# A change to a kernel

A Trainium2 kernel in raw Bass. Each change is traced through the code before it is run; then its result is given, and at the end why.

## The inputs

From the reference program:

~~~python
kernel_name = 'mk_xattn_ffn_d2_seqx_r4_8f97bb'
~~~

The reference program's inputs, by name, type and shape:

~~~text
x: float32 [32, 128, 256]
ctx_1024: float32 [32, 128, 256]
itok_BxS2_0_31: int32 [32, 128]
mask_BxS2_ff1: float32 [32, 128]
L0_xattn_Wq: float32 [256, 256]
L0_xattn_bq: float32 [256]
L0_xattn_Wk: float32 [256, 256]
L0_xattn_bk: float32 [256]
L0_xattn_Wv: float32 [256, 256]
L0_xattn_bv: float32 [256]
L0_xattn_Wo: float32 [256, 256]
L0_xattn_bo: float32 [256]
L0_ffn_router_w: float32 [8, 256]
L0_ffn_w1: float32 [8, 1024, 256]
L0_ffn_w2: float32 [8, 256, 1024]
L0_ffn_expert_scale: float32 [8]
L1_xattn_Wq_c: float32 [256, 256]
L1_xattn_bq_c: float32 [256]
L1_xattn_Wk_s: float32 [256, 256]
L1_xattn_bk_s: float32 [256]
L1_xattn_Wv_s: float32 [256, 256]
L1_xattn_bv_s: float32 [256]
L1_xattn_Wq_s: float32 [256, 256]
L1_xattn_bq_s: float32 [256]
L1_xattn_Wk_c: float32 [256, 256]
L1_xattn_bk_c: float32 [256]
L1_xattn_Wv_c: float32 [256, 256]
L1_xattn_bv_c: float32 [256]
L1_xattn_Wg: float32 [256, 512]
L1_xattn_bg: float32 [256]
L1_ffn_Wg: float32 [256, 8]
L1_ffn_bg: float32 [8]
L1_ffn_W1: float32 [8, 256, 1024]
L1_ffn_W2: float32 [8, 256, 1024]
L1_ffn_W3: float32 [8, 1024, 256]
~~~

## The kernel

This version passes the check below. Parts that the changes do not touch are left out, as marked.

~~~python
from contextlib import ExitStack
import concourse.bass as bass
import concourse.mybir as mybir
ALU = mybir.AluOpType
ACT = mybir.ActivationFunctionType
AX = mybir.AxisListType
F32, F16, I32, U32 = mybir.dt.float32, mybir.dt.float16, mybir.dt.int32, mybir.dt.uint32
P = 128
NB = 32
D = 256
DC = D // P
HEADS, HD = 16, 16
# ... lines 13 to 15 left out
F = 1024
# ... lines 17 to 25 left out
CAP = int(T / E * 1.25)
SPARE1 = E * CAP
CBLK = CAP // P
X_SCALE, W_SCALE, H_SCALE = 64.0, 1024.0, 64.0
M_SCALE = 16.0
# ... lines 31 to 35 left out
def build(nc, a, out):
    with ExitStack() as ctx:
        SHARED, WEIGHTS, WORK = 14 * 1024, E * CH0 * 2 * F * 2, 67424
        map_begin = (nc.sbuf_base + 31) // 32 * 32
        nc.bump_sbuf(SHARED + WEIGHTS + WORK)
        def region(at, size):
            end = [map_begin + at, map_begin + at + size]
            def place(name, shape, dt=F32):
                n = 2 if dt == F16 else 4
                for k in shape[1:]:
                    n *= k
                t = nc.alloc_sbuf_tensor_at(name, shape, dt, offset=end[0])
                end[0] += (n + 31) // 32 * 32
                assert end[0] <= end[1], (name, end)
                return t
            return place
        sb = region(0, SHARED)
        owned = []
        def sem(name):
            s = nc.alloc_semaphore(name=name)
            owned.append(s)
            return s
        psem = sem
# ... lines 59 to 70 left out
        regions = sb("region", [P, 2, E])
# ... lines 72 to 75 left out
        ctxT = sb("ctxT", [P, 2, DC, P])
# ... lines 77 to 79 left out
        psum = ctx.enter_context(nc.psum_tensor("psum", [P, 8, 512], F32))
# ... lines 81 to 95 left out
        s_const = sem("const_loaded")
# ... lines 97 to 103 left out
        def ctx_tile(b):
            t = a["ctxT"][b:b + 1] if isinstance(b, int) else a["ctxT"][bass.ds(b, 1)]
            return t.rearrange("a p c t -> (a p) c t")
# ... lines 107 to 109 left out
        def due(v):
            return not isinstance(v, int) or v > 0
# ... lines 112 to 117 left out
        def load_sems(name):
            return [sem(f"{name}_p{i}") for i in range(2)]
# ... lines 120 to 126 left out
        a_left, a_cleared = sem("a_left"), sem("a_cleared")
        scat = [sem(f"a_scat{i}") for i in range(4)]
        x3_st, row_st = load_sems("x3_st"), sem("row_st")
# ... lines 130 to 136 left out
        f_ld, turn_done, turn_out, col_done, col_out, fold_done, fold_out = sem("f_load"), *(psem(f"f_{n}") for n in (
            "turn", "turno", "col", "colo", "fold", "foldo"))
        kept = len(owned)
        SC = D ** -0.5
        flat = lambda t: t[:, :, :].rearrange("p c d -> p (c d)")
        bqc, bks, bqs, bkc = (score_b[:, i, :] for i in range(len(BN)))
        mc, ms = score_w["Wq_c"], score_w["Wq_s"]
# ... lines 144 to 179 left out
        def fold_act(act):
            act.wait_ge(col_done, 1)
            act.activation(bm[:, :, :].rearrange("p d c -> p (d c)"), psum[:, 2, 0:4], ACT.Copy, scale=SC)
            act.activation(consts[:, :], psum[:, 2, 4:10], ACT.Copy, scale=SC).then_inc(col_out, 1)
# ... lines 184 to 186 left out
        def first_attention():
            work = region(SHARED + WEIGHTS, A_WORK)
            stage = work("stage", [P, 2, F])
            def sa(name, shape, dt=F32):
                return work(name, shape, dt)
            NR, SB = 4, 3
# ... lines 193 to 203 left out
            DIG = 8
            NC = DIG + 3
# ... lines 206 to 236 left out
            kv_const, q_const, a_const = sem("kv_const"), sem("q_const"), sem("a_const")
            made, ident_ready, fill_ready, sel_steps, sel_ready, qb_ready = (psem(n) for n in (
                "made", "ident_ready", "fill_ready", "sel_steps", "sel_ready", "qb_ready"))
            bo_done, bo_ready, code_steps, code_ready, code_st, code_ld = (
                psem("bo_done"), psem("bo_ready"), psem("code_steps"), psem("code_ready"), sem("code_st"), load_sems("code_ld"))
            row_ld, rowf_ready, rowt_done, col_ready = sem("row_ld"), psem("rowf_ready"), psem("rowt_done"), psem("col_ready")
            x_ld, ctx_ld, mask_ld = [sem(f"x_ld{i}") for i in range(4)], load_sems("ctx_ld"), load_sems("mask_ld")
            x1_st, xs_st, stage_ld = load_sems("x1_st"), load_sems("xs_st"), load_sems("stage_ld")
# ... lines 245 to 251 left out
            s_done = [psem(f"s_done{i}") for i in range(NR)]
# ... lines 253 to 255 left out
            pv_done = [psem(f"pv_done{i}") for i in range(4)]
# ... lines 257 to 292 left out
            def nth(b):
                return 16 * (b // 2 + 1)
            def a_sync(sp):
                def load_x(b):
                    if inside(b):
# ... lines 298 to 301 left out
                        sp.dma_start(x8[:, b % 8, :], tile(a["x"], b)).then_inc(x_ld[b % 4], 16)
                def load_ctx(b):
                    if inside(b):
                        if due(b - 1):
                            sp.wait_ge(kv_done, b - 1)
                        sp.dma_start(ctxT[:, b % 2, :, :], ctx_tile(b)).then_inc(ctx_ld[b % 2], 16)
# ... lines 308 to 371 left out
                for p in range(2):
                    sp.wait_ge(x1_st[p], nth(NB - 2 + p))
                    sp.wait_ge(xs_st[p], nth(NB - 2 + p))
# ... lines 375 to 485 left out
            def a_act(act):
# ... lines 487 to 496 left out
                def normalise_x(b):
                    if inside(b):
                        act.wait_ge(n1_rstd, 3 * b + 3)
                        act.wait_ge(x_ld[b % 4], 16 * (b // 4 + 1))
                        if due(b):
                            act.wait_ge(xt_done, b)
                        act.activation(xn[:, :], x8[:, b % 8, :], ACT.Identity, bias=rstd1[:, b % 2, 1:2],
                                       scale=rstd1[:, b % 2, 0:1]).then_inc(xn_ready, 1)
# ... lines 505 to 549 left out
                def expo(b, r):
                    if inside(b):
# ... lines 552 to 554 left out
                        if due(b):
                            for j in range(4):
                                act.wait_ge(pv_done[j], b)
                        act.activation(pT[:, r, :, :].rearrange("p j q -> p (j q)"), psum[:, SB + r, :], ACT.Exp,
                                       bias=amc[:, b:b + 1]).then_inc(exp_done[r], 1)
                def pvT_out(b):
                    if inside(b):
                        for j in range(4):
                            act.wait_ge(pv_done[j], b + 1)
# ... lines 564 to 572 left out
                def high(b):
                    if inside(b):
                        act.wait_ge(stage_ld[b % 2], nth(b))
                        act.activation(piece(arena, b, 0), stage[:, b % 2, :], ACT.Copy, scale=W_SCALE).then_inc(stage_hi, 1)
                def normalise_x1(b):
                    if inside(b):
# ... lines 579 to 581 left out
                        if due(b - 1):
                            act.wait_ge(xs_st[p], nth(b - 2))
                            act.wait_ge(x2t_done, b - 1)
                        act.activation(xn2[:, p, :], xnew[:, p, :], ACT.Identity, bias=rstd2[:, p, 1:2],
                                       scale=rstd2[:, p, 0:1]).then_inc(xn2_ready, 1)
# ... lines 587 to 628 left out
            def a_pe(pe):
# ... lines 630 to 639 left out
                def scores(b):
                    if inside(b):
# ... lines 642 to 649 left out
                        for c in range(DC):
                            for e in range(2):
                                for r in range(NR):
# ... lines 653 to 656 left out
                                    if j == HB - 1:
                                        i.then_inc(s_done[r], 1)
# ... lines 659 to 682 left out
                def values(b):
                    if inside(b):
# ... lines 685 to 687 left out
                        for h in range(HEADS):
# ... lines 689 to 691 left out
                            if t == 3:
                                i.then_inc(pv_done[j], 1)
# ... lines 694 to 727 left out
                def project_kv(b):
                    if inside(b):
                        pe.wait_ge(ctx_ld[b % 2], nth(b))
# ... lines 731 to 744 left out
                        for c in range(DC):
                            i = pe.matmul(psum[:, 1, 256:512], ctxT[:, b % 2, c, :], wv[:, c, :], start=(c == 0), stop=(c == DC - 1))
# ... lines 747 to 827 left out
            def a_dve(dve, tables):
# ... lines 829 to 836 left out
                def stats1(b):
                    if inside(b):
                        dve.wait_ge(x_ld[b % 4], 16 * (b // 4 + 1))
# ... lines 840 to 846 left out
                def residual(b):
                    if inside(b):
# ... lines 849 to 851 left out
                        if due(b - 1):
                            dve.wait_ge(x1_st[p], nth(b - 2))
# ... lines 854 to 871 left out
                def maxima(b):
                    if inside(b):
                        if due(b):
                            dve.wait_ge(m_ready, b)
                        for r in range(NR):
                            dve.wait_ge(s_done[r], b + 1)
# ... lines 878 to 903 left out
                def low(b):
                    if inside(b):
                        dve.wait_ge(stage_hi, b + 1)
                        dve.scalar_tensor_tensor(out=piece(arena, b, 1), in0=stage[:, b % 2, :], scalar=W_SCALE,
# ... lines 908 to 1056 left out
        def first_experts():
            work = region(SHARED + WEIGHTS, STAGED + 41 * 1024)
            stage = work("b_tables", [P, 2, F])
            def sa(name, shape, dt=F32):
                return work("b_" + name, shape, dt)
# ... lines 1062 to 1068 left out
            NX, NT = 6, 4
# ... lines 1070 to 1073 left out
            xT = sa("xT", [P, NT, 2, DC, P], F16)
# ... lines 1075 to 1080 left out
            g_ld, i_ld = [sem(f"b_gather{i}") for i in range(NX)], [sem(f"b_ids{i}") for i in range(NX)]
            xT_ld = [sem(f"b_xT{i}") for i in range(NT)]
            hT_ld, y_st = load_sems("b_hT"), load_sems("b_store")
            hT_high, xT_high = sem("b_hT_high"), sem("b_xT_high")
            xhi_ready, xlo_ready, up_done, silu_done, hi_done, lo_done, down_done, y_ready = (psem(f"b_{n}") for n in (
                "xhi", "xlo", "up", "silu", "hi", "lo", "down", "y"))
            def nth(j, n=2):
                return 16 * (j // n + 1)
            def inside(j):
                return 0 <= j < N_B
            def b_pool(pool, clear, scaled):
                def load_ids(j):
                    if inside(j):
                        if j == FIRST:
                            pool.wait_ge(t_ready, 2)
                        if due(j - NX + 1):
                            pool.wait_ge(g_ld[j % NX], nth(j - NX, NX))
                        pool.indirect_dma_start(gi[:, j % NX, :], None, ids[0], bass.IndirectOffsetOnAxis(ap=ypos[:, j:j + 1], axis=0)
                                                ).then_inc(i_ld[j % NX], 16)
                def gather(j):
                    if inside(j):
# ... lines 1102 to 1104 left out
                        pool.wait_ge(i_ld[j % NX], nth(j, NX))
# ... lines 1106 to 1117 left out
                scaled(pool)
                for p in range(2):
                    pool.wait_ge(y_st[p], nth(N_B - 2 + (N_B + p) % 2))
# ... lines 1121 to 1175 left out
            def b_dve(dve):
                def low_x(j):
                    if inside(j):
                        p = j % NT
                        dve.wait_ge(xhi_ready, j + 1)
                        dve.scalar_tensor_tensor(out=x16[:, p, 1, :], in0=xg[:, j % NX, :], scalar=X_SCALE, in1=x16[:, p, 0, :],
# ... lines 1182 to 1194 left out
            def b_act(act, load_weights):
                def high_x(j):
                    if inside(j):
                        p = j % NT
                        act.wait_ge(g_ld[j % NX], nth(j, NX))
                        if due(j - NT + 1):
                            act.wait_ge(xT_ld[p], nth(j - NT, NT))
                        if j == NT:
                            act.wait_ge(xT_high, 16)
                        act.activation(x16[:, p, 0, :], xg[:, j % NX, :], ACT.Copy, scale=X_SCALE).then_inc(xhi_ready, 1)
                def silu(j):
                    if inside(j):
# ... lines 1207 to 1209 left out
                        for half in range(2):
                            act.wait_ge(up_done, 2 * j + half + 1)
                            act.activation(hid[:, p, half * 512:(half + 1) * 512], psum[:, 1 + 2 * p + half, :], ACT.Silu,
                                           scale=1.0 / (X_SCALE * W_SCALE)).then_inc(silu_done, 1)
                        act.wait_ge(silu_done, 2 * j + 2)
                        if due(j - 1):
                            act.wait_ge(hT_ld[p], nth(j - 2))
                        if j == 2:
                            act.wait_ge(hT_high, 16)
                        act.activation(h16[:, p, 0, :], hid[:, p, :], ACT.Copy, scale=H_SCALE).then_inc(hi_done, 1)
                def y_out(j):
                    if inside(j):
                        p = j % 2
                        act.wait_ge(down_done, j + 1)
                        if due(j - 1):
                            act.wait_ge(y_st[p], nth(j - 2))
                        act.activation(ys[:, p, :], psum[:, 6 + p, 0:D], ACT.Copy, scale=1.0 / (H_SCALE * W_SCALE)).then_inc(y_ready, 1)
                act.activation(hid[:, 0, 0:1], xn2T[:, 0, 0:1], ACT.Silu)
                for j in range(-4, N_B + 2):
# ... lines 1229 to 1231 left out
                    if j >= 14:
                        load_weights(act, j - 14)
            def b_pe(pe):
# ... lines 1235 to 1238 left out
                def up(j):
                    if inside(j):
# ... lines 1241 to 1246 left out
                        else:
                            pe.wait_ge(xT_ld[j % NT], nth(j, NT))
                        if due(j - 1):
                            pe.wait_ge(silu_done, 2 * (j - 1))
                        for half in range(2):
# ... lines 1252 to 1254 left out
                            for n, (px, pw, c) in enumerate(terms):
                                if j == 0 and half == 0 and n == 2 * DC:
                                    pe.wait_ge(xT_ld[0], 16)
                                i = pe.matmul(psum[:, 1 + 2 * p + half, :], xT[:, j % NT, px, c, :], weights(e, c, pw, half * 512, 512),
                                              start=(n == 0), stop=(n == len(terms) - 1))
                            i.then_inc(up_done, 1)
                def down(j):
                    if inside(j):
# ... lines 1263 to 1266 left out
                        else:
                            pe.wait_ge(hT_ld[p], nth(j))
# ... lines 1269 to 1277 left out
                                          start=(n == 0), stop=(n == len(terms) - 1))
                        i.then_inc(down_done, 1)
# ... lines 1280 to 1286 stand in the diff
                        if j == 0:
                            sp.wait_ge(xhi_ready, 1)
                            sp.dma_start_transpose(xT[:, 0, 0, :, :], x16[:, 0, 0, :]).then_inc(xT_high, 16)
                            sp.wait_ge(xlo_ready, 1)
                            sp.dma_start_transpose(xT[:, 0, 1, :, :], x16[:, 0, 1, :]).then_inc(xT_ld[0], 16)
                            return
                        sp.wait_ge(xlo_ready, j + 1)
                        if due(j - NT + 1):
                            sp.wait_ge(up_done, 2 * (j - NT + 1))
                        sp.dma_start_transpose(xT[:, p, :, :, :].rearrange("p h c t -> p (h c) t"),
                                               x16[:, p, :, :].rearrange("p h d -> p (h d)")).then_inc(xT_ld[p], 16)
                def transpose_h(j):
                    if inside(j):
                        p = j % 2
                        if j == 0:
                            sp.wait_ge(hi_done, 1)
                            sp.dma_start_transpose(hT[:, 0, 0, :, :], h16[:, 0, 0, :]).then_inc(hT_high, 16)
                            sp.wait_ge(lo_done, 1)
                            sp.dma_start_transpose(hT[:, 0, 1, :, :], h16[:, 0, 1, :]).then_inc(hT_ld[0], 16)
                            return
                        sp.wait_ge(lo_done, j + 1)
                        if due(j - 1):
                            sp.wait_ge(down_done, j - 1)
                        sp.dma_start_transpose(hT[:, p, :, :, :].rearrange("p h c t -> p (h c) t"),
                                               h16[:, p, :, :].rearrange("p h f -> p (h f)")).then_inc(hT_ld[p], 16)
                def store(j):
                    if inside(j):
                        sp.wait_ge(y_ready, j + 1)
                        sp.dma_start(tile(ys_d, j), ys[:, j % 2, :]).then_inc(y_st[j % 2], 16)
                for j in range(-3, N_B + 2):
                    transpose_h(j)
                    store(j - 2)
# ... lines 1319 to 1324 stand in the diff
        def second_attention():
            early, in_tables = region(SHARED + WEIGHTS + STAGED + 41 * 1024, A_WORK - STAGED - 41 * 1024), region(SHARED + WEIGHTS, STAGED)
            work = region(SHARED, 44 * 1024)
            def sa(name, shape, dt=F32):
                return work("c_" + name, shape, dt)
            def se(name, shape, dt=F32):
                return (in_tables if name in ("wg", "bv", "Wv_high") else early)("c_" + name, shape, dt)
            x6 = se("x6", [P, 6, D])
            wvc, wvs = se("Wv_c", [P, DC, D + 1]), se("Wv_s", [P, DC, D + 1])
            wg = se("wg", [P, 2 * DC, D])
            bg = se("bg", [P, DC])
            bv = se("bv", [P, 2, D + 1])
# ... lines 1337 to 1341 left out
            NY = 4
# ... lines 1343 to 1350 stand in the diff
            pr = sa("pr", [P, 2, P])
            prT = sa("prT", [P, 2, P])
# ... lines 1353 to 1361 left out
            gcum, gat = sa("gcum", [P, RG, E]), sa("gat", [P, RG, E])
# ... lines 1363 to 1369 stand in the diff
            ts_done, tc_done, ts_out, tc_out, vs_done, vc_done, vs_ready, vc_ready = (psem(f"c_{n}") for n in (
                "tsp", "tcp", "tso", "tco", "vsp", "vcp", "vs", "vc"))
            s_done, m_steps, m_ready, e_done, p_steps, p_ready, tp_done, pT_ready = (psem(f"c_{n}") for n in (
                "s", "ms", "m", "e", "ps", "p", "tp", "pT"))
            pv_done, both_ready, gate_done, th_ready, r_steps, r_ready, back_done, x3_ready = (psem(f"c_{n}") for n in (
# ... lines 1375 to 1393 left out
            def nth(b, n=2):
                return 16 * (b // n + 1)
            NL = 7
            def load_weights(eng, i):
                loads_ = [(wvc[:, :, 0:D], a["L1_Wv_c"]), (wvs[:, :, 0:D], a["L1_Wv_s"])]
                loads_ += [(wg[:, :, :], a["L1_Wg"]), (wr[:, :, :], a["L1_router"])]
                loads_ += [(bg[:, :], a["L1_bg"])]
                loads_ += [(bv[:, d, 0:D], a[f"L1_{n}"].partition_broadcast(P)) for d, n in enumerate(("bvc", "bvs"))]
# ... lines 1402 to 1406 left out
            def scaled(pool):
                pool.wait_ge(c_const, 16 * NL)
                pool.wait_ge(col_out, 1)
                for k, wt in enumerate((wvc, wvs)):
                    pool.tensor_copy(wt[:, :, D:D + 1].rearrange("p c a -> p (c a)"), consts[:, 2 * k:2 * k + 2])
                pool.tensor_copy(bv[:, :, D:D + 1].rearrange("p d a -> p (d a)"), consts[:, 4:6])
                pool.tensor_copy(gi[:, :, :], slots[:, :, :])
                pool.tensor_scalar(bg[:, :], bg[:, :], 0.5, None, ALU.mult).then_inc(c_cast, 1)
            def load_x1(sp, b):
                if inside(b):
                    if due(b - 5):
                        sp.wait_ge(x3_ready, b - 5)
# ... lines 1419 to 1432 stand in the diff
                        sp.wait_ge(x3_ready, b + 1)
# ... lines 1434 to 1439 left out
                for b in range(NB + 2):
# ... lines 1441 to 1447 stand in the diff
                    sp.wait_ge(x3_st[p], nth(NB - 2 + p))
                    sp.wait_ge(xs_st[p], nth(NB - 2 + p))
                for p in range(NS):
                    sp.wait_ge(scat[p], scattered(len(GROUPS) - NS + (p - len(GROUPS)) % NS))
            def c_pool(pool):
                bound = pool.to_reg(SPARE1 - 1)
                def gather(b):
                    if inside(b):
                        if b == 0:
                            pool.wait_ge(c_cast, 1)
                        if due(b - NY + 1):
                            pool.wait_ge(x2_ready, b - NY + 1)
                        for k in range(2):
                            pool.indirect_dma_start(yg[:, b % NY, k, :], None, ys_d, bass.IndirectOffsetOnAxis(ap=gi[:, b, k:k + 1], axis=0)
                                                    ).then_inc(yg_ld[b % NY], 16)
# ... lines 1463 to 1514 left out
                for p in range(2):
                    pool.wait_ge(x3_st[p], nth(NB - 2 + p))
                    pool.wait_ge(xs_st[p], nth(NB - 2 + p))
                for p in range(NS):
                    pool.wait_ge(scat[p], scattered(len(GROUPS) - NS + (p - len(GROUPS)) % NS))
            def c_act(act):
# ... lines 1521 to 1524 left out
                def normalise_x(b):
                    if inside(b):
# ... lines 1527 to 1529 left out
                        act.activation(xn[:, :], x6[:, b % 6, :], ACT.Identity, bias=rstd1[:, b % 2, 1:2], scale=rstd1[:, b % 2, 0:1]).then_inc(xn_ready, 1)
                def xnT_out(b):
                    if inside(b):
                        act.wait_ge(xt_done, b + 1)
                        if due(b - 1):
                            act.wait_ge(s_done, b - 1)
# ... lines 1536 to 1554 stand in the diff
                        if due(b):
                            act.wait_ge(p_ready, b)
# ... lines 1557 to 1560 left out
                def pT_out(b):
                    if inside(b):
                        act.wait_ge(tp_done, b + 1)
                        if due(b):
                            act.wait_ge(pv_done, b)
                        act.activation(prT[:, :, :].rearrange("p d k -> p (d k)"), psum[:, 4, 0:2 * P], ACT.Copy).then_inc(pT_ready, 1)
                def both_out(b):
                    if inside(b):
                        act.wait_ge(pv_done, b + 1)
# ... lines 1570 to 1572 left out
                def gate(b):
                    if inside(b):
# ... lines 1575 to 1577 left out
                        for c in range(DC):
                            i = act.activation(th[:, b % 2, c, :], psum[:, 6, c * P:(c + 1) * P], ACT.Tanh, bias=bg[:, c:c + 1], scale=0.5)
                        i.then_inc(th_ready, 1)
                def normalise_x3(b):
                    if inside(b):
                        p = b % 2
                        act.wait_ge(n2_rstd, 3 * b + 3)
                        if due(b - 1):
                            act.wait_ge(xs_st[p], nth(b - 2))
                            act.wait_ge(x2t_done, b - 1)
                        act.activation(xn2[:, p, :], xnew[:, p, :], ACT.Identity, bias=rstd2[:, p, 1:2],
                                       scale=rstd2[:, p, 0:1]).then_inc(xn2_ready, 1)
# ... lines 1590 to 1595 left out
                def second_exp(g):
                    n = GROUPS[g][1]
                    act.wait_ge(d_ready, g + 1)
# ... lines 1599 to 1607 stand in the diff
                for b in range(NB + 3):
# ... lines 1609 to 1615 stand in the diff
                    rows_out(b + 1)
                    pT_out(b)
# ... lines 1618 to 1620 left out
            def c_pe(pe):
# ... lines 1622 to 1624 left out
                def project(wt, src, at):
                    for o in range(DC):
                        for c in range(DC):
                            i = pe.matmul(psum[:, 0, at + o * P:at + (o + 1) * P], wt[:, c, o * P:(o + 1) * P], src[:, c, :],
                                          start=(c == 0), stop=(c == DC - 1))
                    return i
                def project_v(wt, src, bank):
                    for c in range(DC):
                        i = pe.matmul(psum[:, bank, 0:D + 1], src[:, c, :], wt[:, c, :], start=(c == 0), stop=(c == DC - 1))
# ... lines 1634 to 1646 stand in the diff
                        if due(b):
                            pe.wait_ge(xnT_ready, b)
# ... lines 1649 to 1653 left out
                def from_rows(b):
                    if inside(b):
# ... lines 1656 to 1662 stand in the diff
                                              start=(k == 0), stop=(k == len(parts) - 1))
                        i.then_inc(tc_done, 1)
# ... lines 1665 to 1669 left out
                def scores(b):
                    if inside(b):
                        pe.wait_ge(ts_out, b + 1)
                        if due(b):
                            pe.wait_ge(e_done, b)
# ... lines 1675 to 1684 stand in the diff
                        pe.wait_ge(p_ready, b + 1)
                        pe.wait_ge(xnT_ready, min(b + 2, NB))
# ... lines 1687 to 1689 left out
                def values(b):
                    if inside(b):
                        pe.wait_ge(pT_ready, b + 1)
                        pe.wait_ge(vs_ready, b + 1)
                        pe.wait_ge(vc_ready, b + 1)
                        if due(b):
                            pe.wait_ge(both_ready, b)
# ... lines 1697 to 1703 stand in the diff
                        pe.wait_ge(both_ready, b + 1)
                        if due(b):
# ... lines 1706 to 1747 left out
                        i = pe.matmul(psum[:, 7, tot:tot + E], ones16[:, :], ghots16[:, j, :], start=(j == 0), stop=(j == n - 1))
                    i.then_inc(cnt_done, 1)
# ... lines 1750 to 1756 stand in the diff
                for b in range(NB + 3):
# ... lines 1758 to 1764 stand in the diff
                    transpose_p(b)
                    logits(b - 2)
# ... lines 1767 to 1769 left out
            def c_dve(dve):
# ... lines 1771 to 1773 left out
                def add_experts(b):
                    if inside(b):
                        x, rw = x6[:, b % 6, :], routew[:, b, :]
                        dve.wait_ge(yg_ld[b % NY], 2 * nth(b, NY))
                        dve.wait_ge(x_ld[b % 6], nth(b, 6))
                        if due(b - 1):
                            dve.wait_ge(n1_rstd, 3 * (b - 1))
                        dve.scalar_tensor_tensor(out=ytmp[:, :], in0=yg[:, b % NY, 0, :], scalar=rw[:, 0:1], in1=x,
                                                 op0=ALU.mult, op1=ALU.add).then_inc(x2_steps, 1)
                        dve.wait_ge(x2_steps, 2 * b + 1)
                        dve.scalar_tensor_tensor(out=x, in0=yg[:, b % NY, 1, :], scalar=rw[:, 1:2], in1=ytmp[:, :],
# ... lines 1785 to 1787 left out
                        dve.wait_ge(x2_steps, 2 * b + 2)
                        dve.bn_aggr(mv1[:, b % 2, :], st1[:, :]).then_inc(n1_stat, 1)
# ... lines 1790 to 1796 stand in the diff
                        dve.wait_ge(m_steps, 2 * b + 2)
                        dve.tensor_tensor(mneg[:, :], q, mtop[:, :], ALU.subtract).then_inc(m_ready, 1)
# ... lines 1799 to 1822 left out
                def residual(b):
                    if inside(b):
                        p = b % 2
                        dve.wait_ge(back_done, b + 1)
                        if due(b - 1):
                            dve.wait_ge(x3_st[p], nth(b - 2))
# ... lines 1829 to 1835 left out
                        dve.bn_aggr(mv2[:, p, :], st2[:, :]).then_inc(n2_stat, 1)
# ... lines 1837 to 1849 stand in the diff
                        dve.wait_ge(x_high, b + 1)
# ... lines 1851 to 1853 left out
                        dve.scalar_tensor_tensor(out=x16[:, b % 2, 1, :, :], in0=xT[:, b % 2, :, :], scalar=X_SCALE, in1=x16[:, b % 2, 0, :, :],
                                                 op0=ALU.mult, op1=ALU.subtract).then_inc(x_low, 1)
                def split_weights():
                    dve.wait_ge(fold_out, 2)
                    dve.tensor_scalar(mcs[:, 0, :, :], mc[:, :, :], M_SCALE, None, ALU.mult).then_inc(w_split, 1)
                    dve.tensor_scalar(wvh[:, :, :], wvc[:, :, :], W_SCALE, None, ALU.mult).then_inc(w_split, 1)
                    dve.wait_ge(w_split, 2)
                    dve.scalar_tensor_tensor(out=mcs[:, 1, :, :], in0=mc[:, :, :], scalar=M_SCALE, in1=mcs[:, 0, :, :],
                                             op0=ALU.mult, op1=ALU.subtract).then_inc(w_split, 1)
                    dve.wait_ge(w_split, 3)
                    dve.scalar_tensor_tensor(out=wvl, in0=wvc[:, :, :], scalar=W_SCALE, in1=wvh[:, :, :],
# ... lines 1865 to 1892 left out
                def weights_out(g):
# ... lines 1894 to 1899 left out
                    dve.tensor_scalar(gz[:, 0:n], ge[:, 0:n], 1.0, H_SCALE * W_SCALE, ALU.add, ALU.mult).then_inc(w_steps, 1)
# ... lines 1901 to 1915 left out
                def slots_out(g):
# ... lines 1917 to 1930 left out
                    if due(g - NS + 1):
# ... lines 1932 to 1939 stand in the diff
                for b in range(NB + 3):
# ... lines 1941 to 1945 left out
                    if g is not None:
# ... lines 1947 to 1953 stand in the diff
                    top(b - 2)
                    if last_of(b - 2) is not None:
                        hots(last_of(b - 2))
# ... lines 1957 to 1963 stand in the diff
        RING = 4
        assert NQ + CBLK == 8 and PIECES[-1][1] == P
        def second_experts():
            work = region(SHARED + 44 * 1024, WEIGHTS - 44 * 1024)
            def sa(name, shape, dt=F32):
                return work("d_" + name, shape, dt)
# ... lines 1970 to 1972 left out
            xT = sa("xT", [P, 2, 2, DC, CAP], F16)
# ... lines 1974 to 1979 left out
            d_ids, d_idx, w_ld = load_sems("d_ids"), psem("d_idx"), load_sems("d_weights")
            g_ld = [[sem(f"d_gather{p}_{k}") for k in range(CBLK)] for p in range(2)]
            row_ld, d_clear = sem("d_row_load"), psem("d_clear")
# ... lines 1983 to 1997 left out
            def load_weights(sp, u, fc):
# ... lines 1999 to 2002 left out
            def first_weights(sp):
                for u in range(2):
                    load_weights(sp, u, u)
            def d_sync(sp):
# ... lines 2007 to 2009 left out
                def body(e, p):
                    for fc in range(FC):
                        load_weights(sp, e * FC + fc + 4, fc)
                for u in range(2, 4):
                    load_weights(sp, u, u)
# ... lines 2015 to 2055 left out
            def d_pe(pe):
# ... lines 2057 to 2063 left out
                def up(e, p, fc, q):
# ... lines 2065 to 2072 left out
                    for m in range(2):
                        terms = [(c, px, pw) for c in range(DC) for px, pw in ((0, 0), (1, 0), (0, 1))]
                        for k, (c, px, pw) in enumerate(terms):
                            col = (m * DC + c) * P
                            i = pe.matmul(psum[:, q, m * n:(m + 1) * n], w16[:, fc % RING, pw, col:col + P], xT[:, p, px, c, at:at + n],
# ... lines 2078 to 2130 left out
            def d_act(act):
                def high_w(u, fc):
                    if is_unit(u):
# ... lines 2134 to 2136 left out
                        act.activation(w16[:, fc % RING, 0, :], wst[:, fc % 2, :], ACT.Copy, scale=W_SCALE).then_inc(whi, 1)
                def high_x(e, p, k):
                    act.wait_ge(tx_done, CBLK * e + k + 1)
                    act.activation(xT[:, p, 0, :, k * P:(k + 1) * P], turned(e, k).rearrange("p (c t) -> p c t", c=DC),
                                   ACT.Copy, scale=X_SCALE).then_inc(xhi, 1)
                def silu(u, fc, q):
# ... lines 2143 to 2146 left out
                    act.activation(sg[:, fc % 2, at:at + n], psum[:, q, 0:n], ACT.Silu, scale=1.0 / (X_SCALE * W_SCALE)).then_inc(silu_done, 1)
# ... lines 2148 to 2182 left out
            def d_dve(dve):
                def low_w(u, fc):
                    if is_unit(u):
                        dve.wait_ge(whi, u + 1)
                        dve.scalar_tensor_tensor(out=w16[:, fc % RING, 1, :], in0=wst[:, fc % 2, :], scalar=W_SCALE, in1=w16[:, fc % RING, 0, :],
                                                 op0=ALU.mult, op1=ALU.subtract).then_inc(wlo, 1)
                def low_x(e, p, k):
                    dve.wait_ge(xhi, CBLK * e + k + 1)
                    dve.scalar_tensor_tensor(out=xT[:, p, 1, :, k * P:(k + 1) * P],
                                             in0=turned(e, k).rearrange("p (c t) -> p c t", c=DC),
                                             scalar=X_SCALE, in1=xT[:, p, 0, :, k * P:(k + 1) * P],
                                             op0=ALU.mult, op1=ALU.subtract).then_inc(xlo, 1)
                def hidden(u, fc, q):
# ... lines 2196 to 2199 left out
                    dve.scalar_tensor_tensor(out=hf[:, fc % 2, at:at + n], in0=psum[:, q, n:2 * n], scalar=H_SCALE / (X_SCALE * W_SCALE),
# ... lines 2201 to 2253 left out
        a_sync, a_pool, a_act, a_pe, a_dve, a_clear = first_attention()
        a_sems = owned[kept:]
# ... lines 2256 to 2268 stand in the diff
            def _(pool):
                a_pool(pool)
                b_pool(pool, a_clear, c_scaled)
                c_pool(pool)
                d_pool(pool)
            @block.scalar
            def _(act):
                a_act(act)
                fold_act(act)
                b_act(act, c_weights)
                c_act(act)
                d_act(act)
            @block.tensor
            def _(pe):
# ... lines 2283 to 2285 left out
                c_pe(pe)
                d_pe(pe)
            @block.vector
            def _(dve):
                a_dve(dve, tables)
                b_dve(dve)
                c_dve(dve)
                d_dve(dve)
def kernel(**inputs):
# ... lines 2295 to 2310 left out
    arrays = {
        "x": g["x"].reshape(T, D),
        "ctxT": g["ctx_1024"].transpose(0, 2, 1).reshape(NB, DC, P, P).transpose(0, 2, 1, 3),
# ... lines 2314 to 2334 left out
~~~

## The check

Each version is built for the chip and then run in the instruction-level simulator with its race detector on. The run must end, and the outputs must be finite and agree with the reference within bounds. A version can fail by a data race, a semaphore race, a deadlock, NaN or inf, wrong values, a read of memory that it has not written, or a refusal by the build. The simulator fills memory that was never written with NaN and refuses most reads of bytes that still belong to an earlier tile.

## Change 1, to the kernel above

~~~diff
--- before.py
+++ after.py
@@ -1280,7 +1280,7 @@
                 for j in range(-1, N_B + 1):
                     up(j + 1)
                     down(j - 1)
-            def b_sync(sp, first_rows):
+            def b_sync(sp, first_rows, first_ctx):
                 def transpose_x(j):
                     if inside(j):
                         p = j % NT
@@ -1319,6 +1319,7 @@
                     transpose_x(j + 3)
                     if j == N_B - 4:
                         first_rows(sp)
+                first_ctx(sp)
                 for p in range(2):
                     sp.wait_ge(y_st[p], nth(N_B - 2 + (N_B + p) % 2))
             return b_sync, b_pool, b_act, b_pe, b_dve, tables
@@ -1343,8 +1344,14 @@
             yg = sa("yg", [P, NY, 2, D])
             ytmp = sa("ytmp", [P, D])
             xT = sa("xT", [P, 2, DC, P])
-            tcT, tsT = sa("tcT", [P, 2, DC, P]), sa("tsT", [P, 2, DC, P])
-            va = sa("va", [P, 2, 2, D + 1])
+            tcT = sa("tcT", [P, 2, DC, P])
+            CA = 5
+            NC = CA + 1
+            tsT = sa("tsT", [P, NC, DC, P])
+            late = region(SHARED + WEIGHTS - 20480, 20480)
+            more_ctx = late("c_more_ctx", [P, NC - 2, DC, P])
+            ctx_at = [ctxT[:, i, :, :] for i in range(2)] + [more_ctx[:, i, :, :] for i in range(NC - 2)]
+            va = late("c_va", [P, NC, 2, D + 1])
             mtop, mneg = sa("mtop", [P, 2]), sa("mneg", [P, 2])
             ex = sa("ex", [P, 2, P])
             rsum, rinv = sa("rsum", [P, 2]), sa("rinv", [P, 2])
@@ -1363,7 +1370,7 @@
             gslot = sa("gslot", [P, RG * 2])
             gsidx, gsidw = sa("gsidx", [P, NS, RG * 2], U32), sa("gsidw", [P, NS, RG * 2, 2], I32)
             c_const, c_cast = sem("c_const"), psem("c_cast")
-            yg_ld, x_ld, ctx_ld = [sem(f"c_gather{i}") for i in range(NY)], [sem(f"c_row{i}") for i in range(6)], load_sems("c_ctx")
+            yg_ld, x_ld, ctx_ld = [sem(f"c_gather{i}") for i in range(NY)], [sem(f"c_row{i}") for i in range(6)], [sem(f"c_ctx{i}") for i in range(3)]
             xs_st, scat = load_sems("c_xs_st"), [sem(f"c_scat{i}") for i in range(NS)]
             x2_steps, x2_ready, n1_stat, n1_rstd, xn_ready, xt_done, xnT_ready = (psem(f"c_{n}") for n in (
                 "x2s", "x2", "n1stat", "n1rstd", "xn", "xt", "xnT"))
@@ -1419,14 +1426,19 @@
                     sp.dma_start(x6[:, b % 6, :], tile(x1, b)).then_inc(x_ld[b % 6], 16)
             def load_ctx(sp, b):
                 if inside(b):
-                    if due(b - 1):
-                        sp.wait_ge(s_done, b - 1)
-                    sp.dma_start(ctxT[:, b % 2, :, :], ctx_tile(b)).then_inc(ctx_ld[b % 2], 16)
+                    if due(b - CA):
+                        sp.wait_ge(s_done, b - CA)
+                    if due(b - 2):
+                        sp.wait_ge(ctx_ld[b % 3], nth(b - 3, 3))
+                    sp.dma_start(ctx_at[b % NC], ctx_tile(b)).then_inc(ctx_ld[b % 3], 16)
             def first_rows(sp):
                 sp.wait_ge(a_cleared, 1)
                 for b in range(2):
                     load_ctx(sp, b)
                     load_x1(sp, b)
+            def first_ctx(sp):
+                for b in range(2, NC):
+                    load_ctx(sp, b)
             def c_sync(sp, first_weights):
                 def store(b):
                     if inside(b):
@@ -1441,7 +1453,7 @@
                     if b == NB:
                         first_weights(sp)
                     load_x1(sp, b + 3)
-                    load_ctx(sp, b + 2)
+                    load_ctx(sp, b + NC)
                     store_n(b - 2)
                     store(b - 1)
                 for p in range(2):
@@ -1536,19 +1548,19 @@
                             act.wait_ge(vc_done, b - 1)
                         act.activation(x16[:, b % 2, 0, :, :].rearrange("p c t -> p (c t)"), psum[:, 4, D:2 * D], ACT.Copy, scale=X_SCALE).then_inc(x_high, 1)
                         act.activation(xT[:, b % 2, :, :].rearrange("p c t -> p (c t)"), psum[:, 4, D:2 * D], ACT.Copy).then_inc(xnT_ready, 1)
-                def turned_out(b, d, t, done, ready, scale):
+                def turned_out(b, d, t, n, done, ready, scale):
                     if inside(b):
                         act.wait_ge(done, b + 1)
-                        if due(b - 1):
-                            act.wait_ge(s_done, b - 1)
+                        if due(b - n + 1):
+                            act.wait_ge(s_done, b - n + 1)
                         for c in range(DC):
-                            i = act.activation(t[:, b % 2, c, :], psum[:, 0, d * D + c * P:d * D + (c + 1) * P], ACT.Identity,
+                            i = act.activation(t[:, b % n, c, :], psum[:, 0, d * D + c * P:d * D + (c + 1) * P], ACT.Identity,
                                                bias=bm[:, d, c:c + 1], scale=scale)
                         i.then_inc(ready, 1)
                 def ctx_out(b):
-                    turned_out(b, 0, tsT, ts_done, ts_out, SC)
+                    turned_out(b, 0, tsT, NC, ts_done, ts_out, SC)
                 def rows_out(b):
-                    turned_out(b, 1, tcT, tc_done, tc_out, SC / (X_SCALE * M_SCALE))
+                    turned_out(b, 1, tcT, 2, tc_done, tc_out, SC / (X_SCALE * M_SCALE))
                 def expo(b):
                     if inside(b):
                         act.wait_ge(m_ready, b + 1)
@@ -1599,9 +1611,10 @@
                     if due(g):
                         act.wait_ge(w_ready, g)
                     act.activation(ge[:, 0:n], gd[:, 0:n], ACT.Exp).then_inc(ge_ready, 1)
+                for b in range(CA):
+                    ctx_out(b)
                 normalise_x(0)
                 xnT_out(0)
-                ctx_out(0)
                 normalise_x(1)
                 rows_out(0)
                 xnT_out(1)
@@ -1609,7 +1622,7 @@
                     if last_of(b - 3) is not None:
                         second_exp(last_of(b - 3))
                     expo(b)
-                    ctx_out(b + 1)
+                    ctx_out(b + CA)
                     normalise_x3(b - 2)
                     gate(b - 1)
                     x2T_out(b - 2)
@@ -1634,13 +1647,13 @@
                     return i
                 def from_ctx(b):
                     if inside(b):
-                        pe.wait_ge(ctx_ld[b % 2], nth(b))
-                        if due(b):
-                            pe.wait_ge(tc_out, b)
-                        project(ms, ctxT[:, b % 2, :, :], 0).then_inc(ts_done, 1)
+                        pe.wait_ge(ctx_ld[b % 3], nth(b, 3))
+                        if due(b):
+                            pe.wait_ge(ts_out, b)
+                        project(ms, ctx_at[b % NC], 0).then_inc(ts_done, 1)
                         if due(b):
                             pe.wait_ge(vs_ready, b)
-                        project_v(wvs, ctxT[:, b % 2, :, :], 2).then_inc(vs_done, 1)
+                        project_v(wvs, ctx_at[b % NC], 2).then_inc(vs_done, 1)
                 def transpose_x(b):
                     if inside(b):
                         pe.wait_ge(xn_ready, b + 1)
@@ -1656,7 +1669,7 @@
                         p, parts = b % 2, [(c, px, pw) for c in range(DC) for px, pw in ((0, 0), (0, 1), (1, 0))]
                         pe.wait_ge(x_high, b + 1)
                         pe.wait_ge(x_low, b + 1)
-                        pe.wait_ge(ts_out, b + 1)
+                        pe.wait_ge(ts_out, min(b + CA, NB))
                         for o in range(DC):
                             for k, (c, px, pw) in enumerate(parts):
                                 i = pe.matmul(psum[:, 0, D + o * P:D + (o + 1) * P], mcs[:, pw, c, o * P:(o + 1) * P], x16[:, p, px, c, :],
@@ -1675,10 +1688,10 @@
                         if due(b - 2):
                             pe.wait_ge(x2T_ready, b - 2)
                         for c in range(DC):
-                            pe.matmul(psum[:, 3, P:2 * P], tsT[:, b % 2, c, :], xT[:, b % 2, c, :], start=(c == 0), stop=(c == DC - 1))
+                            pe.matmul(psum[:, 3, P:2 * P], tsT[:, b % NC, c, :], xT[:, b % 2, c, :], start=(c == 0), stop=(c == DC - 1))
                         pe.wait_ge(tc_out, b + 1)
                         for c in range(DC):
-                            i = pe.matmul(psum[:, 3, 0:P], tcT[:, b % 2, c, :], ctxT[:, b % 2, c, :], start=(c == 0), stop=(c == DC - 1))
+                            i = pe.matmul(psum[:, 3, 0:P], tcT[:, b % 2, c, :], ctx_at[b % NC][:, c, :], start=(c == 0), stop=(c == DC - 1))
                         i.then_inc(s_done, 1)
                 def transpose_p(b):
                     if inside(b):
@@ -1697,7 +1710,7 @@
                         for d in range(2):
                             for c in range(DC):
                                 at = (d * DC + c) * P
-                                i = pe.matmul(psum[:, 5, at:at + P], va[:, b % 2, 1 - d, c * P:(c + 1) * P], prT[:, d, :], start=True, stop=True)
+                                i = pe.matmul(psum[:, 5, at:at + P], va[:, b % NC, 1 - d, c * P:(c + 1) * P], prT[:, d, :], start=True, stop=True)
                         i.then_inc(pv_done, 1)
                 def gate(b):
                     if inside(b):
@@ -1750,7 +1763,8 @@
                 pe.wait_ge(fold_out, 2)
                 pe.wait_ge(col_out, 1)
                 pe.wait_ge(w_split, 4)
-                from_ctx(0)
+                for b in range(CA):
+                    from_ctx(b)
                 transpose_x(0)
                 from_rows(0)
                 transpose_x(1)
@@ -1758,7 +1772,7 @@
                     scores(b)
                     if last_of(b - 3) is not None:
                         count(last_of(b - 3))
-                    from_ctx(b + 1)
+                    from_ctx(b + CA)
                     gate(b - 1)
                     transpose_x3(b - 2)
                     from_rows(b + 1)
@@ -1790,7 +1804,7 @@
                 def softmax(b):
                     if inside(b):
                         dve.wait_ge(s_done, b + 1)
-                        q = va[:, b % 2, :, D:D + 1].rearrange("p d a -> p (d a)")
+                        q = va[:, b % NC, :, D:D + 1].rearrange("p d a -> p (d a)")
                         dve.tensor_reduce(mtop[:, :], psum[:, 3, 0:2 * P].rearrange("p (d k) -> p d k", d=2), AX.X, ALU.max).then_inc(m_steps, 1)
                         dve.wait_ge(m_steps, 2 * b + 1)
                         dve.tensor_tensor(mtop[:, :], mtop[:, :], q, ALU.add).then_inc(m_steps, 1)
@@ -1837,13 +1851,13 @@
                 def vs_out(b):
                     if inside(b):
                         dve.wait_ge(vs_done, b + 1)
-                        if due(b - 1):
-                            dve.wait_ge(pv_done, b - 1)
-                        dve.tensor_tensor(va[:, b % 2, 1, :], psum[:, 2, 0:D + 1], bv[:, 1, :], ALU.add).then_inc(vs_ready, 1)
+                        if due(b - CA):
+                            dve.wait_ge(pv_done, b - CA)
+                        dve.tensor_tensor(va[:, b % NC, 1, :], psum[:, 2, 0:D + 1], bv[:, 1, :], ALU.add).then_inc(vs_ready, 1)
                 def vc_out(b):
                     if inside(b):
                         dve.wait_ge(vc_done, b + 1)
-                        dve.scalar_tensor_tensor(out=va[:, b % 2, 0, :], in0=psum[:, 1, 0:D + 1], scalar=1.0 / (X_SCALE * W_SCALE), in1=bv[:, 0, :],
+                        dve.scalar_tensor_tensor(out=va[:, b % NC, 0, :], in0=psum[:, 1, 0:D + 1], scalar=1.0 / (X_SCALE * W_SCALE), in1=bv[:, 0, :],
                                                  op0=ALU.mult, op1=ALU.add).then_inc(vc_ready, 1)
                 def low_rows(b):
                     if inside(b):
@@ -1932,8 +1946,10 @@
                         dve.wait_ge(scat[g % NS], scattered(g - NS))
                     dve.tensor_copy(gsidx[:, g % NS, 0:2 * n], gslot[:, 0:2 * n]).then_inc(slot_ready, 1)
                 split_weights()
+                for b in range(CA - 1):
+                    vs_out(b)
                 add_experts(0)
-                vs_out(0)
+                vs_out(CA - 1)
                 add_experts(1)
                 low_rows(0)
                 vc_out(0)
@@ -1947,7 +1963,7 @@
                         weights_out(g)
                         places(g)
                     mix(b - 1)
-                    vs_out(b + 1)
+                    vs_out(b + CA)
                     vc_out(b + 1)
                     if g is not None and last_of(b - 2) is not None:
                         slots_out(g)
@@ -1957,7 +1973,7 @@
                     elif g is not None:
                         slots_out(g)
                     residual(b - 1)
-            return c_sync, c_pool, c_act, c_pe, c_dve, load_weights, scaled, first_rows
+            return c_sync, c_pool, c_act, c_pe, c_dve, load_weights, scaled, first_rows, first_ctx
         PIECES = [(at, min(2 * P, CAP - at)) for at in range(0, CAP, 2 * P)]
         NQ = len(PIECES)
         UW = 2 * DC * P + D
@@ -2256,13 +2272,13 @@
         b_sync, b_pool, b_act, b_pe, b_dve, tables = first_experts()
         for s in a_sems:
             nc.release_semaphore(s)
-        c_sync, c_pool, c_act, c_pe, c_dve, c_weights, c_scaled, c_first_rows = second_attention()
+        c_sync, c_pool, c_act, c_pe, c_dve, c_weights, c_scaled, c_first_rows, c_first_ctx = second_attention()
         d_sync, d_pool, d_act, d_pe, d_dve, d_first_weights = second_experts()
         with nc.Block() as block:
             @block.sync
             def _(sp):
                 a_sync(sp)
-                b_sync(sp, c_first_rows)
+                b_sync(sp, c_first_rows, c_first_ctx)
                 c_sync(sp, d_first_weights)
                 d_sync(sp)
             @block.gpsimd
~~~

### Trace

1. The hunks in order.
- `b_sync` takes `first_ctx` and calls it after its loop, before the `y_st` waits.
- `tsT` grows from 2 to `NC` = 6 slots. `va` moves to a new region `late` with 6 slots. `more_ctx` adds 4 context slots, and `ctx_at` joins them to the two of `ctxT`.
- `ctx_ld` becomes 3 semaphores.
- `load_ctx` reuses slots at `b % NC`, with a new wait on its own semaphore. `first_ctx` loads contexts 2..5, and the loop loads `b + NC`.
- `turned_out` takes a depth `n`; `ctx_out` uses 6 and `rows_out` uses 2. ACT runs `ctx_out` 0..4 first, then `ctx_out(b + CA)`.
- PE: `from_ctx` waits `ts_out` instead of `tc_out` (bank 0), `from_rows` waits `ts_out` at `min(b + CA, NB)`, the operands are re-slotted, and the prologue runs `from_ctx` 0..4.
- DVE: `softmax`, `vs_out` and `vc_out` are re-slotted. `vs_out` 0..3 runs before `add_experts(0)`, and `vs_out(4)` after it.
- The return tuple and the call sites carry `first_ctx`.

2. Space. A `tsT` slot is 2·128·4 = 1024 B, so `tsT` goes from 2048 to 6144 (+4096). The old `va` was 2·2·257·4 = 4112, padded to 4128, and leaves `work`. The 44 KiB region shrinks by 32 B. In `late`, `more_ctx` is 4·1024 = 4096 and `va` is 6·2·257·4 = 12336, padded to 12352. The sum is 16448 of 20480, so the assert in `place` holds, and the total bump is unchanged.

3. What else owns the bytes of `late`? They are the tail of the expert weight arena, which PE reads through `weights(...)` in the first experts. `first_ctx` starts with `load_ctx(2)`: `due(-3)` and `due(0)` are false, so that DMA has no wait of its own. The order must come from SP's earlier work. The loop runs j to N_B+1, whose `store(N_B - 1)` executes `sp.wait_ge(y_ready, j + 1)`, that is N_B. `y_ready` follows `act.wait_ge(down_done, j + 1)`, and `down_done` sits on the last matmul of the last block. The Trainium skill's TensorE page states that matmuls complete in program order, so every arena read is finished before the DMA is issued.

4. Is `va` in `late` written too early? `vs_out(0)` waits `vs_done` 1, from PE work issued after all expert matmuls. `vc_out(0)` comes later on the DVE queue. No arena reader remains.

5. The tail also falls in the second experts' region, which starts at SHARED+44 KiB and ends with the weights. `first_weights(sp)` runs at b == NB, when SP has waited for `x3_ready` 31. Its DMAs fill `wst`, whose allocation is left out (lines 1970 to 1979). `late` covers only the last 20 KiB. The other second-expert writers printed follow on their own queues after the last attention blocks. No printed line shows an overlap, so a small risk remains.

6. Context slot reuse. `load_ctx(6)` goes to slot 0 and waits `s_done` ≥ 1, so `scores(0)`, the last reader of context 0, is done. `load_ctx(17)` waits `s_done` ≥ 12, which means `scores(11)` in slot 5; 17 % 6 = 5. `load_ctx(31)` waits 26, `scores(25)` in slot 1; 31 % 6 = 1. The earlier `from_ctx` reads precede `scores` on PE.

7. Can partial DMA increments satisfy a wait? Load 3 waits `ctx_ld[0]` ≥ 16, load 5 waits `ctx_ld[2]` ≥ 16, and load 6 waits `ctx_ld[0]` ≥ 32. Each semaphore has one load in flight. PE waits 16·(b//3+1) for block b: b=0 gives 16, b=3 gives 32, b=31 gives 176 on semaphore 1, whose eleventh load it is. The values agree.

8. Bank 0 without `tc_out`. Could `from_ctx` write the bank while ACT reads the rows half? In trip b PE runs `scores(b)`, which does `pe.wait_ge(tc_out, b + 1)`, before `from_ctx(b + 5)`; the latest `from_rows` before it was block b. That read is over. `from_rows(b + 1)` then waits `ts_out` ≥ b+6, the evacuation of `from_ctx(b + 5)`. In the prologue `from_rows(0)` waits 5 after `from_ctx(4)`. Near the end `min` caps the wait at 32, which `ctx_out(31)` reaches. The removed wait is covered on both sides.

9. Bank 2: `from_ctx(b)` waits `vs_ready` ≥ b before `project_v`. Prologue `from_ctx(4)` needs 4, supplied by `vs_out` 0..3, which DVE runs before the possibly long `add_experts(0)`. `from_ctx(5)` needs 5, from `vs_out(4)`, and that itself waits only for `vs_done` 5.

10. Slots of `tsT` and `va`. `ctx_out(6)` waits `s_done` ≥ 1, freeing slot 0. `vs_out(6)` waits `pv_done` ≥ 1, `values(0)` done. `vc_out(6)` has no wait of its own, but `vs_out(6)` ran earlier on DVE, at trip 1, with that wait. At b=31 the `pv_done` wait is 26, and slot 1's previous owner is 25.

11. Deadlock. SP at trip b waits `s_done` b+1 for `load_ctx(b + 6)`; the removed `load_ctx(b + 2)` waited the same value at the same spot. `from_ctx(b + 5)` then needs a load issued at SP trip b-1, as before. `vs_out(b + 5)` waits `pv_done` b, also the old value. ACT's prologue `ctx_out` 0..4 needs `ts_done`, and PE's five `from_ctx` need only `ts_out`, `vs_ready` and loads already issued by SP. No cycle appears.

12. Moved reads. `ctx_out` now runs before `normalise_x(0)`; is its bias `bm` ready? ACT waits `ts_done`, and PE passed `pe.wait_ge(col_out, 1)` first; `col_out` rises on the activation after the one writing `bm`. `vs_out(0)` now precedes `add_experts(0)`, whose gather wait had followed `c_cast`; is column D of `bv` ready? Pool writes it before the `c_cast` increment. `split_weights` already reads all of `wvc`, whose column D Pool writes in the same run, and its only printed wait on another engine is `fold_out`; so an ordering after `c_cast` has to sit in the left-out start of `c_dve`. That line is unseen and leaves some doubt.

13. Operands: `ctx_at[b % NC][:, c, :]` slices a [P, DC, P] view, as `project` already did with its argument. Shapes, dtypes and partition starts are unchanged, and the one extra semaphore is small.

14. Weighing: no certain fault was found. The riskiest new access is the unguarded `load_ctx(2)` into the weight arena, closed by `sp.wait_ge(y_ready, j + 1)` in `store(N_B - 1)`. If the forecast fails, a data race on `late` against the second experts' prefetch or on `bv` is the likeliest form. The forecast is a pass.

Verdict before the run: it passes the check (chance of passing: 84 in 100).

### Result

The version passed the check.

## Why change 1 passed

A near version failed with a data race:

~~~text
PsumBankConflict: PSUM bank conflict (core 0): PE WRITE(psum) and the earlier Activation READ(psum) both use PSUM bank 0, partitions 0-31, and nothing orders them: the earlier instruction is Activation instruction #1062 and engine PE is only synchronized with Activation instructions through #1058.
Prior Instruction I-7475 : ACT Activation out=[dt.float32@c_tsT_173_set+1408:[[1536, 128], [1, 128]]] in=[dt.float32@psum_set+128:[[4096, 128], [1, 128]], dt.float32@c_bm_91_set+1:[[4, 128], [1, 1]], 0.0625, 0] func=ActivationFunctionType.Identity  update:S[c_tso]++1
[cut]
~~~

From that version to this one:

~~~diff
--- before.py
+++ after.py
@@ -1670,5 +1670,5 @@
                         pe.wait_ge(x_high, b + 1)
                         pe.wait_ge(x_low, b + 1)
-                        pe.wait_ge(ts_out, b + 1)
+                        pe.wait_ge(ts_out, min(b + CA, NB))
                         for o in range(DC):
                             for k, (c, px, pw) in enumerate(parts):
~~~

The easiest place to break was PSUM bank 0, which `from_ctx` and `from_rows` share. The change lets `from_ctx` run five blocks ahead: in trip 0 PE issues `from_ctx(5)`, then `from_rows(1)`. The latter may write columns from `D` on only after ACT has evacuated `from_ctx(5)` from columns 0 to D-1. Disjoint columns do not help: the Trainium skill's PSUM page says two engines on one bank and quadrant collide whatever the address.

`pe.wait_ge(ts_out, min(b + CA, NB))` asks for 6 at b = 1, which is `ctx_out(5)`; `min` caps it at the 32 increments there are.

The near version asked for `b + 1`, that is 2, long since met. Its message names an ACT read of bank 0 into `c_tsT` at +1408 = 5·256 + 128: slot 5, c = 1, so `ctx_out(5)` at its first use. The PE write is likely `from_rows(1)`; the message does not name it.

`from_rows(0)` escaped there because `x_high` 1 comes after `ctx_out` 0 to 4 on ACT's queue, while `x_high` 2 comes before `ctx_out(5)`. In the kernel before, `b + 1` sufficed, since `from_ctx(b)` was the latest one.

On a chip. No chip run of this version is shown, and a pass in the simulator leaves that open.

The trace in hindsight. The forecast was right. Step 8 decided it: it pairs `from_rows(b + 1)` with `ts_out` ≥ b+6, the wait whose loss the near run punishes, and covers the other direction through `tc_out` in `scores`. Step 14 ranked `load_ctx(2)` as riskiest; the near run shows bank 0 was at least as exposed.

The 16448 bytes, the slot owners 11 and 25, the count 176 and the waits of 26 all hold.

Steps 5 and 12 rested on left-out lines, the second experts' allocations and the start of `c_dve`. The pass settles both for the simulator: no race on `late` or on column D of `bv` was reported.

To carry over. When a producer is moved several blocks ahead and shares a PSUM bank with another matmul group, recount every wait that guards the bank against the newest producer issued before it, and cap it at the last block.
